# A change to a kernel

A Trainium2 kernel in raw Bass. Each change is traced through the code before it is run; then its result is given, and at the end why.

## The inputs

The reference program's inputs, by name, type and shape:

~~~text
x: float32 [64, 32, 512]
ctx_768: float32 [64, 257, 384]
L0_xattn_Wq: float32 [512, 1024]
L0_xattn_Wk: float32 [384, 1024]
L0_xattn_Wv: float32 [384, 1024]
L0_xattn_Wo: float32 [1024, 512]
L0_xattn_bo: float32 [512]
L0_attn_Wq: float32 [512, 1024]
L0_attn_Wk: float32 [512, 1024]
L0_attn_Wv: float32 [512, 1024]
L0_attn_Wo: float32 [1024, 512]
L0_attn_rel_bias_emb: float32 [32, 16]
L0_ffn_clip_x: float32 [1]
L0_ffn_clip_down: float32 [1]
L0_ffn_w_gate: float32 [1408, 512]
L0_ffn_w_up: float32 [1408, 512]
L0_ffn_w_down: float32 [512, 1408]
~~~

## The kernel

This version passes the check below. Parts that the changes do not touch are left out, as marked.

~~~python
from contextlib import ExitStack
import concourse.bass as bass
import numpy as np
from concourse import mybir
ALU = mybir.AluOpType
ACT = mybir.ActivationFunctionType
F32 = mybir.dt.float32
F32R = mybir.dt.float32r
BF16 = mybir.dt.bfloat16
I32 = mybir.dt.int32
AX_X = mybir.AxisListType.X
P = 128
EPS = 1e-5
RSQRT_SEED = 0x5F3759DF
ROUND = 1.5 * 2.0 ** 23
BUCKETS = 32
class Places:
    def __init__(self, nc, at):
        self.nc, self.at, self.end, self.where = nc, at, nc.sbuf_usable_end, {}
    def __call__(self, name, shape, dtype):
        size = int(np.prod(shape[1:])) * mybir.dt.size(dtype)
        self.where[name] = self.at
        t = self.nc.alloc_sbuf_tensor_at(name, shape, dtype, offset=self.at)
        self.at += -(-size // 32) * 32
        assert self.at <= self.end, (name, self.at, self.end)
        return t
def cross_units(last):
    u = []
    def pT(b):
        return [(("PT", b, 0), "t1"), (("PT", b, 1), "t0"), (("PL", b), "t1")]
    def pv(b, m):
        return [(("PV", b, m), ("o0", "o1")[(b * 3 + m + 1) % 2])]
    def qk(i):
        banks = (("s0", "s1"), ("q0", "q1"))[i % 2]
        return [(("QK", i // 3, i % 3, par), banks[par]) for par in range(2)] if not last else []
    def ct(b, c):
        return [(("CT", b + 1, c), ("t0", "t1")[c % 2])] if not (last and b == 3) else []
    def q(n):
        return [(("Q", n), ("q0", "q1")[n])] if not last else []
    for b in range(4):
        before = b > 0
# ... lines 42 to 59 left out
    half, exact = BUCKETS // 2, BUCKETS // 4
# ... lines 61 to 70 left out
def self_units(first=False, last=False, weights=False):
    ahead = [(("XT2",), "o1"), (("Q2", 0), "o0"), (("Q2", 1), "o1"), (("K2", 0), "q0"), (("K2", 1), "q1")]
    if first:
        return ahead
    u = [(("SC", par), ("s0", "s1")[par]) for par in range(2)]
    u += [(("V2", 0), "q0"), (("V2", 1), "q1")]
    u += ahead if not last else []
    u += [(("A2", 0), "s0"), (("A2", 1), "s1")]
    u += [(("GUT",), "t1")] if weights else []
    u.append((("WO2",), "t0"))
    return u
def x_units():
    return [(("XQ", 0), "q0"), (("XQ", 1), "q1")]
def gate_up_units(last=False):
    u = [((w, i), (("s0", "s1"), ("o0", "o1"))[w == "U"][i % 2]) for i in range(11) for w in "GU"]
    return u + [(("DT", 0), "t0"), (("DT", 1), "t1")] + (x_units() if not last else [])
def down_units():
    u = [(("ROW",), "s0")]
    for n in range(4):
        u += [(("DN", n, m), (("q0", "q1", "t0", "t1"), ("s0", "s1", "o0", "o1"))[n % 2][m]) for m in range(4)]
    return u
def numbered(units):
    seen, out = {}, {}
    for unit, bank in units:
        out[unit] = (bank, seen.get(bank, 0))
        seen[bank] = seen.get(bank, 0) + 1
    return out, seen
def build_kernel(nc, x, ctx_768, Wq, Wk, Wv, Wo, bo, a_Wq, a_Wk, a_Wv, a_Wo, rel_emb, clip_x, clip_down,
                 w_gate, w_up, w_down, out):
    NB, SQ, D = x.shape
    SK, DC = ctx_768.shape[1:]
    INNER = Wq.shape[1]
    HEADS, DH = 16, 64
    assert INNER == HEADS * DH and SQ == 32 and SK == 2 * P + 1
    TOK = NB * SQ
    TILES = TOK // P
    KD, KC, KI = D // P, DC // P, INNER // P
    SKP = SK + 1
    QSCALE = 1.0 / 8.0
    HID = w_gate.shape[0]
    FC = HID // P
    NCH = TOK // 512
# ... lines 113 to 118 left out
    with ctx:
        def sem(name):
            return ctx.enter_context(nc.semaphore(name))
        BANKS = ["s0", "s1", "t0", "t1", "o0", "o1", "q0", "q1"]
        bank = {b: ctx.enter_context(nc.psum_tensor(f"psum_{b}", [P, 512], F32)) for b in BANKS}
# ... lines 124 to 136 left out
        lnw = sb("lnw", [P, 16], F32)
        tiny = sb("tiny", [P, 16], F32)
        clips = sb("clips", [P, 2], F32)
        xmax = sb("xmax", [P, TILES], F32)
        PHASES, X_BUFS = sb.at, sb.where["x_ln"]
# ... lines 142 to 168 left out
        TOP = top.at
# ... lines 170 to 172 left out
        KPB = P // BUCKETS
        w2q = sb("w2q", [P, KD, INNER], F32)
        w2k = sb("w2k", [P, KD, INNER], F32)
        FFN = sb.at
        w2_raw, w2_low, w2_high = {"q": w2q, "k": w2k}, {}, {}
        def two_parts(name, shape):
            w2_raw[name] = nc.alloc_sbuf_tensor_at(f"w2{name}_raw", shape, F32, offset=sb.at)
            w2_low[name] = sb(f"w2{name}_low", shape, F32R)
        two_parts("v", [P, KD, INNER])
        two_parts("o", [P, KI, D])
        w2_high["v"] = sb("w2v_high", [P, KD, INNER], F32R)
        bias = sb("bias", [P, HEADS, SQ], F32)
        xnT2 = sb("xnT2", [P, KD, P], F32)
        xnT2_part = sb("xnT2_part", [P, 2, KD, P], F32R)
        assert all(FFN + (n + 1) * FC * 512 * 4 <= sb.at + (n + 2) * 4 * D * 4 for n in range(NCH - 1))
        xn3_all = sb("xn3_all", [P, TILES, D], F32)
        w2_high["o"] = sb("w2o_high", [P, KI, D], F32R)
        qT2 = sb("qT2", [P, KI, P], F32)
# ... lines 191 to 205 left out
        sb = Places(nc, FFN)
        h_all = sb("h_all", [P, NCH, FC, 512], F32)
        wdT = sb("wdT", [P, FC, D], BF16)
        xqT = sb("xqT", [P, KD, TOK], BF16)
        hq = [sb(f"hq{i}", [P, FC, 512], BF16) for i in range(2)]
        row = sb("row", [P, D], F32)
        gu_scale = sb("gu_scale", [P, 2 * FC], F32)
        hmax = sb("hmax", [P, NCH, FC], F32)
        down = sb("down", [P, 4], F32)
        down_scale = sb("down_scale", [P, NCH], F32)
        assert sb.at <= TOP and KD == NCH
        spare = Places(nc, sb.where["hq0"])
        wd_stage = spare("wd_stage", [P, HID], F32)
        wd_nat = spare("wd_nat", [P, HID], BF16)
        x_stage = spare("x_stage", [P, 4, D], F32)
        xq_nat = spare("xq_nat", [P, 4, D], BF16)
        assert spare.at <= sb.where["row"]
# ... lines 223 to 260 left out
        s_pd = sem("probs_in_blocks")
        s_x3 = sem("x_normed_for_ffn")
        s_raw = sem("gate_up_rows_loaded")
        s_wclamp = sem("gate_up_clamped")
        s_wround = sem("gate_up_rounded")
        s_down_raw = sem("down_rows_loaded")
        s_dclamp = sem("down_clamped_above")
        s_dmin = sem("down_clamped_below")
        s_dround = sem("down_rounded")
        s_xclamp = sem("x_clamped")
        s_xround = sem("x_rounded")
        s_hclamp = sem("hidden_clamped")
        s_hround = sem("hidden_rounded")
        s_seen = sem("bank_seen")
        s_clip = sem("clips_loaded")
        s_step3 = sem("vector_step_ffn")
        s_sig = sem("clip_exponentials")
        s_amax = sem("own_max_ready")
        s_amax_all = sem("max_over_partitions")
        s_wide = sem("down_scales_wide")
        s_o = sem("output_tile_ready")
        s_store = [sem(f"output_stored{m}") for m in range(4)]
        s_gu = sem("gate_up_scales_ready")
        s_hmax = sem("hidden_max_ready")
        MAIN, PER = numbered(cross_units(False))
        LAST, _ = numbered(cross_units(True))
# ... lines 287 to 292 left out
        FIRST, BEFORE = numbered(first)
        def uses(unit, t, last=False):
            if t is None:
                return FIRST[unit]
            b, n = (LAST if last else MAIN)[unit]
            return b, t * PER[b] + (BEFORE.get(b, 0) + n)
        def split_only(units):
            return numbered([u for u in units if u[0][0] in ("CT", "PT", "QK", "RT", "W")])
        MAIN_SPLIT, PER_SPLIT = split_only(cross_units(False))
        LAST_SPLIT, _ = split_only(cross_units(True))
        FIRST_SPLIT, BEFORE_SPLIT = split_only(first)
        def splits(unit, t, last=False):
            if t is None:
                return FIRST_SPLIT[unit][1]
            b, n = (LAST_SPLIT if last else MAIN_SPLIT)[unit]
            return t * PER_SPLIT[b] + (BEFORE_SPLIT.get(b, 0) + n)
        def total(*lists):
            out = {b: 0 for b in BANKS}
            for units, times in lists:
                for b, n in numbered(units)[1].items():
                    out[b] += n * times
            return out
        class Stage:
            def __init__(self, start, sections):
                self.sections, self.end = {}, dict(start)
                for name, units, t0, turns in sections:
                    places, per = numbered(units)[0], total((units, 1))
                    at = {b: self.end[b] - per[b] * t0 for b in BANKS}
                    self.sections[name] = (places, per, at)
                    self.end = {b: self.end[b] + per[b] * turns for b in BANKS}
            def __call__(self, unit, t=0, section="first"):
                places, _, _ = self.sections[section]
                b, n = places[unit]
                return b, self.before(b, t, section, n)
            def before(self, b, t, section, n=0):
                _, per, at = self.sections[section]
                return per[b] * t + (at[b] + n)
# ... lines 330 to 334 left out
        U3 = Stage(U2.end, [("first", x_units(), 0, 1),
                            ("loop", gate_up_units(), 0, NCH - 1),
                            ("last", gate_up_units(last=True), NCH - 1, 1),
                            ("down", down_units(), 0, 1)])
        def flat(ap):
            return ap.rearrange("p k n -> p (k n)")
        def empty(pe, place):
            b, n = place
            pe.wait_ge(drained[b], n + 1)
            return bank[b], filled[b]
        def full(eng, place):
            b, n = place
            eng.wait_ge(filled[b], n + 1)
            return bank[b], drained[b]
        def taken(eng, place):
            b, n = place
            eng.wait_ge(drained[b], n + 2)
        def pe_begin(pe, unit, t, last):
            b, n = uses(unit, t, last)
            pe.wait_ge(drained[b], n + 1)
            return bank[b], b
        def pe_xT(pe, t, last=False):
            pe.wait_ge(s_xn, 1 if t is None else t + 2)
            ps, b = pe_begin(pe, ("XT",), t, last)
            for k in range(KD):
                i = pe.transpose(ps[:, k * P:(k + 1) * P], x_nrm[:, k * P:(k + 1) * P], ident[:])
            i.then_inc(filled[b], 1)
        def drained_wait(eng, unit, t, last=False):
            b, n = uses(unit, t, last)
            eng.wait_ge(drained[b], n + 2)
        def pe_q(pe, t, n, last=False):
            if n == 0:
                drained_wait(pe, ("XT",), t)
            ps, b = pe_begin(pe, ("Q", n), t, last)
            for j in range(4):
                for k in range(KD):
                    i = pe.matmul(ps[:, j * P:(j + 1) * P], wq[:, k, (4 * n + j) * P:(4 * n + j + 1) * P],
                                  xnT[:, k, :], start=k == 0, stop=k == KD - 1)
            i.then_inc(filled[b], 1)
        def pe_qk(pe, t, gp, c):
            drained_wait(pe, ("Q", gp), t)
            ps = [pe_begin(pe, ("QK", gp, c, par), t, False) for par in range(2)]
            for h4 in range(4):
                for par in range(2):
                    r = slice(64 * par, 64 * par + 64)
                    i = pe.matmul(ps[par][0][:, h4 * P:(h4 + 1) * P], wkT[r, 4 * gp + h4, c * P:(c + 1) * P],
                                  qT[r, 4 * gp + h4, :], start=True, stop=True)
                    if h4 == 3:
                        i.then_inc(filled[ps[par][1]], 1)
        def pe_ctxT(pe, t, b, chunks=range(KC)):
            for c in chunks:
                ps, bk = pe_begin(pe, ("CT", b, c), t, False)
                for k in range(2):
                    m = pe.transpose(ps[:, k * P:(k + 1) * P], c_raw[:, k, c * P:(c + 1) * P], ident[:])
                m.then_inc(filled[bk], 1)
# ... lines 390 to 407 left out
        def pe_probsT(pe, t, b, last):
            pe.wait_ge(s_prob, 4 * t + (b + 1))
            for k in range(2):
                ps, bk = pe_begin(pe, ("PT", b, k), t, last)
                for rg in range(4):
                    i = pe.transpose(ps[:, rg * P:(rg + 1) * P], probs[b % 2][:, rg, k * P:(k + 1) * P], ident[:])
                i.then_inc(filled[bk], 1)
        def pe_probs_last(pe, t, b, last):
            ps, bk = pe_begin(pe, ("PL", b), t, last)
            for rg in range(4):
                i = pe.transpose(ps[:, rg * P:(rg + 1) * P], probs[b % 2][:, rg, 2 * P:SK].to_broadcast([P, P]), ident[:])
            i.then_inc(filled[bk], 1)
# ... lines 420 to 445 left out
        def pe_wo(pe, t, last):
            pe.wait_ge(s_wo_parts, 2)
            ps, bk = pe_begin(pe, ("WO",), t, last)
            for k in range(KI):
                if k % 4 == 0:
                    drained_wait(pe, ("W", k // 4), t, last)
                for a, w in ((aT_high, wo_high), (aT_high, wo_low), (aT_low, wo_high)):
                    i = pe.matmul(ps[:], a[:, k, :], w[:, k, :], start=k == 0 and a is aT_high and w is wo_high,
                                  stop=k == KI - 1 and a is aT_low)
            i.then_inc(filled[bk], 1)
# ... lines 456 to 494 left out
        def wait_ctx(eng, t, b):
            eng.wait_ge(s_ctx, 64 * t + 16 * (b + 1))
        def act_take(act, unit, t, out, in_, last=False, split=False, **kw):
            b, n = uses(unit, t, last)
            act.wait_ge(filled[b], n + 1)
            nc.scalar.activation(out, in_(bank[b]), ACT.Copy, **kw).then_inc((copied if split else drained)[b], 1)
            if not split:
                pass
        def cols(n):
            return lambda ps: ps[:, 0:n]
        def act_qk(act, t, gp, c, par):
            rg = 2 * gp + par
            act_split(act, ("QK", gp, c, par), t,
                      qk[:, 0, rg, c, :, :].rearrange("p b (h q) -> p h b q", h=4),
                      lambda ps: ps[:].rearrange("p (h b q) -> p h b q", h=4, b=4))
        def act_split(act, unit, t, out, in_, last=False):
            b, n = uses(unit, t, last)
            act.wait_ge(filled[b], n + 1)
            nc.scalar.activation(out, in_(bank[b]), ACT.Copy).then_inc(copied[b], 1)
        def act_probsT(act, t, b, last):
            for k in range(2):
                act_split(act, ("PT", b, k), t, pT[:, 0, k, :], cols(512), last)
        def act_probs_last(act, t, b, last):
            if b:
                drained_wait(act, ("PV", b - 1, 2), t, last)
            act_take(act, ("PL", b), t, p_last[:], cols(512), last)
        def act_ctxT(act, t, b, chunks):
            for c in chunks:
                act_split(act, ("CT", b, c), t, cT[b % 2][:, 0, c, 0:2 * P], cols(2 * P))
        def act_cross_tile(act, t, last=False):
            def exp(b, rg):
                bk, n = uses(("S", b, rg), t, last)
                act.wait_ge(s_max, 16 * t + (4 * b + rg + 1))
                nc.scalar.activation(probs[b % 2][:, rg, 0:SK], bank[bk][:, 0:SK], ACT.Exp, bias=nmax[:, rg:rg + 1],
                                     accum_out=den[:, rg:rg + 1]).then_inc(drained[bk], 1)
            def take_q(n):
                if not last:
                    act_take(act, ("Q", n), t, qT[:, 4 * n:4 * (n + 1), :].rearrange("p k n -> p (k n)"), cols(512),
                             scale=QSCALE)
# ... lines 534 to 562 left out
        def dve_low(dve, unit, t, out, high, in_, last=False):
            b, n = uses(unit, t, last)
            dve.wait_ge(copied[b], splits(unit, t, last) + 1)
            nc.vector.tensor_tensor(out, in_(bank[b]), high.bitcast(F32), ALU.subtract).then_inc(drained[b], 1)
        def dve_qk(dve, t, gp, c, par):
            rg = 2 * gp + par
            v = [qk[:, part, rg, c, :, :].rearrange("p b (h q) -> p h b q", h=4) for part in range(2)]
            dve_low(dve, ("QK", gp, c, par), t, v[1], v[0], lambda ps: ps[:].rearrange("p (h b q) -> p h b q", h=4, b=4))
        def dve_last_key(b, batch):
            later = remT[:, :, :, b:]
            one = later[:, :, :, batch:batch + 1] if isinstance(batch, int) else later[:, :, :, bass.ds(batch, 1)]
            nc.vector.tensor_scalar(cT[b % 2][:, :, :, 2 * P:SK], one.bitcast(F32), 1.0, None, ALU.mult)
        def dve_last_scalars(b, batch):
            later = remT[:, :, :, b:].bitcast(F32)
            high, low = (later[:, part, :, batch:batch + 1] if isinstance(batch, int) else
                         later[:, part, :, bass.ds(batch, 1)] for part in range(2))
            nc.vector.tensor_tensor(c_last[:, b % 2, :].rearrange("p (c a) -> p c a", a=1), high, low,
                                    ALU.add).then_inc(s_last, 1)
        class Chain:
            def __init__(self, dve, done, counter=s_dve):
                self.dve, self.done, self.n, self.counter = dve, done, 0, counter
            def step(self, ins):
                ins.then_inc(self.counter, 1)
                self.n += 1
            def link(self, ins):
                self.step(ins)
                self.dve.wait_ge(self.counter, self.done + self.n)
        LN_STEPS = 19
        def dve_norm_tile(dve, done, wait, source=x_ln, out=x_nrm, ready=s_xn):
            ch = Chain(dve, done)
            V = nc.vector
# ... lines 594 to 604 left out
        def rsqrt(ch, var, y, half, r, eps):
            V = nc.vector
# ... lines 607 to 618 left out
        DVE_STEPS = LN_STEPS + 16 + 16
        def dve_cross_tile(dve, t, norm_later=True, last=False):
# ... lines 621 to 623 left out
            def norm(b, rg):
                bk, k = uses(("S", b, rg), t, last)
                dve.wait_ge(drained[bk], k + 2)
                nc.vector.reciprocal(rden[:, rg:rg + 1], den[:, rg:rg + 1]).then_inc(s_dve, 1)
                n[0] += 1
                dve.wait_ge(s_dve, done + n[0])
                nc.vector.tensor_scalar(probs[b % 2][:, rg, 0:SK], probs[b % 2][:, rg, 0:SK], rden[:, rg:rg + 1], None,
                                        ALU.mult).then_inc(s_dve, 1)
                n[0] += 1
            def probsT_low(b, k):
                dve_low(dve, ("PT", b, k), t, pT[:, 1, k, :], pT[:, 0, k, :], cols(512), last)
            def attended(b, m):
                if m == 0:
                    drained_wait(dve, ("PL", b), t, last)
                    dve.wait_ge(s_last, 4 * t + (b + 1))
                bk, k = uses(("PV", b, m), t, last)
                dve.wait_ge(filled[bk], k + 1)
                nc.vector.scalar_tensor_tensor(oT[:, m, :, b, :], p_last[:].rearrange("p (s q) -> p s q", q=SQ),
                                               c_last[:, b % 2, m:m + 1], bank[bk][:].rearrange("p (s q) -> p s q", q=SQ),
                                               ALU.mult, ALU.add).then_inc(drained[bk], 1)
# ... lines 644 to 694 left out
            dve.wait_ge(s_out, 16 * t + 16)
            nc.vector.tensor_tensor(x_out[:], bank[bk][:], x_res[:], ALU.add).then_inc(drained[bk], 1)
            assert n[0] == DVE_STEPS - (0 if norm_later else LN_STEPS), n[0]
        def pool_split(pool, t, b, step):
# ... lines 699 to 702 left out
            G = nc.gpsimd
# ... lines 704 to 713 left out
        def pool_cross_tile(pool, t, last=False):
            for b in range(4):
                if not (last and b == 3):
                    pool_split(pool, t, b + 1, 8 * t + (3 + 2 * b))
                if b == 2:
                    pool.wait_ge(s_xres, 16 * t + 16)
                    nc.gpsimd.tensor_tensor(x_res[:], x_res[:], bo_all[:], ALU.add).then_inc(s_xb, 1)
        def load_ctx(sp, batch, ahead):
            later = ctx_768[ahead:, :, :]
            keys = later[batch:batch + 1, :, :] if isinstance(batch, int) else later[bass.ds(batch, 1), :, :]
            sp.dma_start(c_raw[:], keys[:, 0:2 * P, :].rearrange("a (k p) d -> p (a k) d", p=P)).then_inc(s_ctx, 16)
        def rows(ap, t, ahead=0):
            later = ap[ahead * P:, :]
            return later[t * P:(t + 1) * P, :] if isinstance(t, int) else later[bass.ds(t * P, P), :]
        def load_w2(sp, name):
            src = dict(q=a_Wq, k=a_Wk, v=a_Wv, o=a_Wo)[name]
            sp.dma_start(w2_raw[name][:], src.rearrange("(k p) n -> p k n", p=P)).then_inc(s_w2[name], 16)
# ... lines 731 to 745 left out
        PARTS = ((0, 0), (0, 1), (1, 0))
        def at(t, section):
            return (0, "first") if t is None else (t, section)
        def pe_project(pe, place, w, n):
            ps, done = empty(pe, place)
            for j in range(4):
                for k in range(KD):
                    i = pe.matmul(ps[:, j * P:(j + 1) * P], w[:, k, (4 * n + j) * P:(4 * n + j + 1) * P],
                                  xnT2[:, k, :], start=k == 0, stop=k == KD - 1)
            i.then_inc(done, 1)
        def pe_self_x(pe, t, section=None):
            pe.wait_ge(s_xn, TILES + 1 if t is None else t + (TILES + 2))
            ps, done = empty(pe, U2(("XT2",), *at(t, section)))
            for k in range(KD):
                i = pe.transpose(ps[:, k * P:(k + 1) * P], x_nrm[:, k * P:(k + 1) * P], ident[:])
            i.then_inc(done, 1)
        def pe_self_q(pe, t, section=None):
            pe.wait_ge(s_xcopy, 1 if t is None else t + 2)
            for n in range(2):
                pe_project(pe, U2(("Q2", n), *at(t, section)), w2q, n)
        def pe_self_k(pe, t, section=None):
            for n in range(2):
                pe_project(pe, U2(("K2", n), *at(t, section)), w2k, n)
        def pe_self_tile(pe, t, section):
# ... lines 770 to 772 left out
            places = [empty(pe, U2(("SC", par), t, section)) for par in range(2)]
            pe.sem_inc(s_seen, 1)
            for j in range(KI):
                for par in range(2):
# ... lines 777 to 826 left out
        def act_copy(act, place, out, rows_=None):
            ps, free = full(act, place)
            nc.scalar.activation(out, ps[:] if rows_ is None else rows_(ps), ACT.Copy).then_inc(free, 1)
        def act_first(act, place, out, ready):
            ps, _ = full(act, place)
            nc.scalar.activation(out, ps[:], ACT.Copy).then_inc(ready, 1)
        def act_self_x(act, t, section=None):
            act_first(act, U2(("XT2",), *at(t, section)), flat(xnT2[:]), s_xcopy)
        def act_self_x_high(act, t, section=None):
            act_copy(act, U2(("XT2",), *at(t, section)), flat(xnT2_part[:, 0, :, :]))
        def act_self_q(act, t, section=None):
            for n in range(2):
                act_copy(act, U2(("Q2", n), *at(t, section)), flat(qT2[:, 4 * n:4 * n + 4, :]))
        def act_self_k(act, t, section=None):
            for n in range(2):
                act_copy(act, U2(("K2", n), *at(t, section)), flat(kT2[:, 4 * n:4 * n + 4, :]))
        def halves(ap):
            n = ap.shape[1] // 2
            return ap[:, 0:n, :], ap[:, n:, :]
        def act_weight(act, name):
            act.wait_ge(s_w2[name], 16)
            for raw_, high in zip(halves(w2_raw[name]), halves(w2_high[name])):
                nc.scalar.activation(high, raw_, ACT.Copy).then_inc(s_whigh, 1)
        def act_self_tile(act, t, section):
            last = section == "last"
# ... lines 852 to 861 left out
            if section == "weights":
                act.wait_ge(s_wclamp, 2 * t + 2)
                nc.scalar.activation(w_nat[:], w_stage[:], ACT.Copy, bias=-ROUND).then_inc(s_wround, 1)
            if not last:
                act_self_k(act, t, section)
# ... lines 867 to 869 left out
        SELF_STEPS = 5 + 2 * LN_STEPS
        DVE_AT2 = DVE_END1 + LN_STEPS + LN_STEPS
        WEIGHT_STEPS = 6
        DVE_END2 = DVE_AT2 + SELF_STEPS * TILES - 2 * LN_STEPS + FC * WEIGHT_STEPS
        def dve_self_tile(dve, t, section, norm_later=True):
            last = section == "last"
            before = 0 if section == "weights" else FC * WEIGHT_STEPS
            steps = SELF_STEPS + (WEIGHT_STEPS if section == "weights" else 0)
            ch = Chain(dve, steps * t + (DVE_AT2 + before - (LN_STEPS if last else 0)))
            V = nc.vector
            for par in range(2):
                ps, free = full(dve, U2(("SC", par), t, section))
                heads = slice(par, HEADS, 2)
                V.tensor_tensor(pr2[:, heads, :], ps[:, 0:KI * SQ].rearrange("p (h k) -> p h k", k=SQ), bias[:, heads, :],
                                ALU.add).then_inc(free, 1)
            for par in range(2):
                taken(dve, U2(("SC", par), t, section))
            ch.link(V.tensor_reduce(mx2[:], pr2[:], AX_X, ALU.max))
            V.tensor_tensor(pr2[:], pr2[:], mx2[:].rearrange("p (h a) -> p h a", a=1).to_broadcast([P, HEADS, SQ]),
                            ALU.subtract).then_inc(s_shift, 1)
# ... lines 890 to 910 left out
            if section == "weights":
                ps, free = full(dve, U2(("GUT",), t, section))
                V.tensor_scalar(wguT[:, :, :, bass.ds(t * P, P)].rearrange("p w k n -> p (w k) n"), bf16_blocks(ps, 2 * D),
                                1.0, None, ALU.mult).then_inc(free, 1)
            ps, free = full(dve, U2(("WO2",), t, section))
            dve.wait_ge(s_xres, 16 * t + 16 * (TILES + 1))
            dve.wait_ge(s_out, 16 * t + 16 * (TILES + 1))
            xn3 = xn3_all[:, bass.ds(t, 1), :].rearrange("p a d -> p (a d)")
            V.tensor_tensor(x_out[:], ps[:], x_res[:], ALU.add).then_inc(free, 1)
            dve_norm_tile(dve, ch.done + ch.n, lambda: taken(dve, U2(("WO2",), t, section)), x_out, xn3, s_x3)
            ch.n += LN_STEPS
            dve.wait_ge(s_x3, t + 1)
            ch.step(V.tensor_reduce(xmax[:, bass.ds(t, 1)], xn3, AX_X, ALU.max, apply_absolute_value=True))
            assert ch.n == steps - (0 if norm_later else LN_STEPS), ch.n
        def clamp(data, inverse, out, link):
            V = nc.vector
            link(V.tensor_scalar(data, data, inverse, 127.0, ALU.mult, ALU.min))
            return V.tensor_scalar(out, data, -128.0, ROUND, ALU.max, ALU.add)
        def dve_gate_up_weights(dve, t, ch):
            V = nc.vector
            dve.wait_ge(s_raw, 32 * t + 32)
            ch.link(V.tensor_reduce(wrow[:, 0:2], w_stage[:], AX_X, ALU.max, apply_absolute_value=True))
            ch.link(V.tensor_scalar(wrow[:, 2:4], wrow[:, 0:2], 1.0 / 127.0, None, ALU.mult))
            ch.step(V.tensor_scalar(gu_wscale[:, :, bass.ds(t, 1)], wrow[:, 2:4].rearrange("p (w a) -> p w a", a=1), 1.0,
                                    None, ALU.mult))
            ch.link(V.reciprocal(wrow[:, 4:6], wrow[:, 2:4]))
            for w in range(2):
                clamp(w_stage[:, w, :], wrow[:, 4 + w:5 + w], w_stage[:, w, :], ch.link).then_inc(s_wclamp, 1)
        def bf16_blocks(ps, width):
            return ps[:].bitcast(BF16)[:, 0:width].rearrange("p (k n) -> p k n", n=P)
        def dve_self_x(dve, t, section=None):
            taken(dve, U2(("XT2",), *at(t, section)))
            nc.vector.tensor_tensor(flat(xnT2_part[:, 1, :, :]), flat(xnT2[:]), flat(xnT2_part[:, 0, :, :]).bitcast(F32),
                                    ALU.subtract).then_inc(s_xlow, 1)
        def dve_weight(dve, name):
            for h in range(2):
                raw_, high, low = (halves(a)[h] for a in (w2_raw[name], w2_high[name], w2_low[name]))
                dve.wait_ge(s_whigh, 2 * "vo".index(name) + h + 1)
                nc.vector.tensor_tensor(low, raw_, high.bitcast(F32), ALU.subtract).then_inc(s_wlow, 1)
        def load_gate_up(sp, t, ahead):
            for w, src in enumerate((w_gate, w_up)):
                sp.dma_start(w_stage[:, w, :], rows(src, t, ahead)).then_inc(s_raw, 16)
        def sp_self_tile(sp, t, section, more_weights=False):
            sp.wait_ge(drained["t0"], U2.before("t0", t, section, 1))
            sp.dma_start(x_res[:], rows(x1_dram, t)).then_inc(s_xres, 16)
            if more_weights:
                sp.wait_ge(s_wround, t + 1)
                load_gate_up(sp, t, 1)
            bk, k = U2(("WO2",), t, section)
            sp.wait_ge(drained[bk], k + 2)
            sp.dma_start(rows(x1_dram, t), x_out[:]).then_inc(s_out, 16)
        PIECES = ((0, 2), (2, 5), (5, 8), (8, FC))
        def tokens(half):
            return slice(2 * half, 2 * half + 2)
        def pe_x(pe, half, n, section, turn):
            pe.wait_ge(s_xround, 2 * turn + (half + 1))
            ps, done = empty(pe, U3(("XQ", half), n, section))
            for k in range(KD):
                for t in range(2):
                    m = pe.transpose(bf16_blocks(ps, 2 * D)[:, 2 * k + t, :], xq_nat[:, 2 * half + t, k * P:(k + 1) * P],
                                     ident16[:])
            m.then_inc(done, 1)
        def pe_gate_up(pe, n, section):
            for b in ("q0", "q1"):
                pe.wait_ge(drained[b], U3.before(b, n, section, 1))
            for i in range(FC):
                for w in range(2):
                    ps, done = empty(pe, U3(("GU"[w], i), n, section))
                    for k in range(KD):
                        m = pe.matmul(ps[:], wguT[:, w, k, i * P:(i + 1) * P], xqT[:, k, bass.ds(n * 512, 512)],
                                      start=k == 0, stop=k == KD - 1)
                    m.then_inc(done, 1)
                if i in (8, 10) and section == "loop":
                    pe_x(pe, i // 2 - 4, n, section, n + 1)
                if i == 10:
                    pe.wait_ge(s_dround, n + 1)
                    for part, chunks in enumerate((range(8), range(8, FC))):
                        ps, done = empty(pe, U3(("DT", part), n, section))
                        for k in chunks:
                            m = pe.transpose(bf16_blocks(ps, 2 * D)[:, k % 8, :], wd_nat[:, k * P:(k + 1) * P], ident16[:])
                        m.then_inc(done, 1)
        def pe_ffn(pe):
            for half in range(2):
                pe_x(pe, half, 0, "first", 0)
            with pe.Fori(0, NCH - 1) as n:
                pe_gate_up(pe, n, "loop")
            pe_gate_up(pe, NCH - 1, "last")
            pe.wait_ge(s_wide, 1)
            ps, done = empty(pe, U3(("ROW",), 0, "down"))
            for c in range(KD):
                m = pe.matmul(ps[:, c * P:(c + 1) * P], sd_wide[:, c, :], ident[:], start=True, stop=True)
            m.then_inc(done, 1)
            for part in range(2):
                taken(pe, U3(("DT", part), NCH - 1, "last"))
            for n in range(NCH):
                banks = [empty(pe, U3(("DN", n, m), 0, "down")) for m in range(4)]
                def products(m, chunks):
                    ps, done = banks[m]
                    for i in chunks:
                        out_ = pe.matmul(ps[:], hq[n % 2][:, i, m * P:(m + 1) * P], wdT[:, i, :], start=i == 0,
                                         stop=i == FC - 1)
                    if chunks[-1] == FC - 1:
                        out_.then_inc(done, 1)
                if n == 0:
                    for p, (i0, i1) in enumerate(PIECES):
                        pe.wait_ge(s_hround, p + 1)
                        for m in range(4):
                            products(m, range(i0, i1))
                else:
                    pe.wait_ge(s_hround, 4 * n + 4)
                    for m in range(4):
                        products(m, range(FC))
        def act_x_round(act, half, turn):
            act.wait_ge(s_xclamp, 2 * turn + (half + 1))
            nc.scalar.activation(xq_nat[:, tokens(half), :], x_stage[:, tokens(half), :], ACT.Copy,
                                 bias=-ROUND).then_inc(s_xround, 1)
        def act_x_take(act, half, n, section, turn):
            ps, free = full(act, U3(("XQ", half), n, section))
            act.sem_inc(s_seen, 1)
            first_token = turn * 512
            later = xqT[:, :, 256 * half:]
            dst = later[:, :, 0:256] if isinstance(turn, int) else later[:, :, bass.ds(first_token, 256)]
            nc.scalar.activation(dst, bf16_blocks(ps, 2 * D).rearrange("p (k t) n -> p k (t n)", t=2),
                                 ACT.Copy).then_inc(free, 1)
        def act_gate_up(act, n, section):
            for i in range(FC):
                empty(act, U3(("U", i), n, section))
                ps, free = full(act, U3(("G", i), n, section))
                nc.scalar.activation(silu[i % 2][:], ps[:], ACT.Silu, scale=gu_scale[:, i:i + 1]).then_inc(free, 1)
                if section == "loop":
                    if i in (6, 8):
                        act_x_round(act, i // 2 - 3, n + 1)
                    if i == 9:
                        act_x_take(act, 0, n, section, n + 1)
            if section == "loop":
                act_x_take(act, 1, n, section, n + 1)
            for part, chunks in enumerate((slice(0, 8), slice(8, FC))):
                ps, free = full(act, U3(("DT", part), n, section))
                act.sem_inc(s_seen, 1)
                nc.scalar.activation(wdT[:, chunks, bass.ds(n * P, P)],
                                     bf16_blocks(ps, 2 * D)[:, 0:chunks.stop - chunks.start, :], ACT.Copy).then_inc(free, 1)
        def act_ffn(act):
            act.wait_ge(s_clip, 32)
            nc.scalar.activation(tiny[:, 0:2], clips[:], ACT.Exp, scale=-1.0).then_inc(s_sig, 1)
            for half in range(2):
                act_x_round(act, half, 0)
            for half in range(2):
                act_x_take(act, half, 0, "first", 0)
            act.wait_ge(s_gu, 1)
            with act.Fori(0, NCH - 1) as n:
                act_gate_up(act, n, "loop")
            act_gate_up(act, NCH - 1, "last")
            act_copy(act, U3(("ROW",), 0, "down"), row[:])
            for n in range(NCH):
                for p, (i0, i1) in enumerate(PIECES):
                    act.wait_ge(s_hclamp, 4 * n + p + 1)
                    if n >= 2 and p == 0:
                        full(act, U3(("DN", n - 2, 3), 0, "down"))
                    nc.scalar.activation(hq[n % 2][:, i0:i1, :], h_all[:, n, i0:i1, :], ACT.Copy,
                                         bias=-ROUND).then_inc(s_hround, 1)
        def dve_x(dve, half, turn, ch):
            later = xn3_all[:, 2 * half:, :]
            data = later[:, 0:2, :] if isinstance(turn, int) else later[:, bass.ds(4 * turn, 2), :]
            clamp(data, tiny[:, 7:8], x_stage[:, tokens(half), :], ch.link).then_inc(s_xclamp, 1)
        def dve_down_scales(dve, n, ch):
            V = nc.vector
            dve.wait_ge(s_down_raw, 16 * n + 16)
            ch.link(V.tensor_reduce(down[:, 0:1], wd_stage[:], AX_X, ALU.max, apply_absolute_value=True))
            ch.link(V.tensor_scalar(down[:, 1:2], down[:, 0:1], 1.0 / 127.0, None, ALU.mult))
            ch.step(V.tensor_scalar(down_scale[:, bass.ds(n, 1)], down[:, 1:2], 1.0, None, ALU.mult))
            ch.link(V.reciprocal(down[:, 2:3], down[:, 1:2]))
        X_STEPS, DOWN_STEPS = 2, 4
        def dve_gate_up(dve, n, section):
            V = nc.vector
            ch = Chain(dve, (X_STEPS + DOWN_STEPS) * n + BEFORE_LOOP3, s_step3)
            def h_of(i):
                return h_all[:, bass.ds(n, 1), i:i + 1, :].rearrange("p a b n -> p (a b n)")
            def h_max(i, count=2):
                taken(dve, U3(("U", i), n, section))
                first = i + 1 - count
                return V.tensor_reduce(hmax[:, bass.ds(n, 1), first:i + 1],
                                       h_all[:, bass.ds(n, 1), first:i + 1, :], AX_X, ALU.max, apply_absolute_value=True)
            for i in range(FC):
                taken(dve, U3(("G", i), n, section))
                ps, free = full(dve, U3(("U", i), n, section))
                V.scalar_tensor_tensor(h_of(i), ps[:], gu_scale[:, FC + i:FC + i + 1], silu[i % 2][:], ALU.mult,
                                       ALU.mult).then_inc(free, 1)
                if i and i % 2 == 0:
                    h_max(i - 1)
                if i == 0:
                    dve_down_scales(dve, n, ch)
                if i == 2:
                    V.tensor_scalar(wd_stage[:], wd_stage[:], down[:, 2:3], 127.0, ALU.mult, ALU.min).then_inc(s_dclamp, 1)
                if i in (4, 6) and section == "loop":
                    dve_x(dve, i // 2 - 2, n + 1, ch)
            h_max(FC - 1, 1).then_inc(s_hmax, 1)
        BEFORE_LOOP3 = 6
        def dve_ffn(dve):
            V = nc.vector
            ch = Chain(dve, 0, s_step3)
            dve.wait_ge(s_dve, DVE_END2)
            V.tensor_reduce(tiny[:, 4:5], xmax[:], AX_X, ALU.max).then_inc(s_amax, 1)
            dve.wait_ge(s_sig, 1)
            ch.link(V.tensor_scalar(tiny[:, 2:4], tiny[:, 0:2], 1.0, None, ALU.add))
            ch.link(V.reciprocal(tiny[:, 2:4], tiny[:, 2:4]))
            dve.wait_ge(s_amax_all, 1)
            ch.link(V.tensor_scalar(tiny[:, 6:7], tiny[:, 5:6], tiny[:, 2:3], 1.0 / 127.0, ALU.mult, ALU.mult))
            ch.link(V.reciprocal(tiny[:, 7:8], tiny[:, 6:7]))
            for half in range(2):
                dve_x(dve, half, 0, ch)
            V.tensor_scalar(gu_scale[:], gu_wscale[:].rearrange("p w c -> p (w c)"), tiny[:, 6:7], None,
                            ALU.mult).then_inc(s_gu, 1)
            dve.wait_ge(s_gu, 1)
            assert ch.n == BEFORE_LOOP3
            with dve.Fori(0, NCH - 1) as n:
                dve_gate_up(dve, n, "loop")
            dve_gate_up(dve, NCH - 1, "last")
            ch = Chain(dve, BEFORE_LOOP3 + (X_STEPS + DOWN_STEPS) * NCH - X_STEPS, s_step3)
            dve.wait_ge(s_hmax, NCH)
            V.tensor_reduce(tiny[:, 8:9], hmax[:].rearrange("p a b -> p (a b)"), AX_X, ALU.max).then_inc(s_amax, 1)
            V.tensor_copy(sd_wide[:], down_scale[:].rearrange("p (c a) -> p c a", a=1).to_broadcast([P, KD, P])).then_inc(s_wide, 1)
            dve.wait_ge(s_amax_all, 2)
            ch.link(V.tensor_scalar(tiny[:, 10:11], tiny[:, 9:10], tiny[:, 3:4], 1.0 / 127.0, ALU.mult, ALU.mult))
            ch.link(V.reciprocal(tiny[:, 11:12], tiny[:, 10:11]))
            def outputs(k):
                for m in range(4):
                    ps, free = full(dve, U3(("DN", k, m), 0, "down"))
                    if k:
                        dve.wait_ge(s_o, 4 * (k - 1) + m + 1)
                    V.tensor_tensor(y_sb[m][:], ps[:], row[:], ALU.mult).then_inc(free, 1)
            for c in range(NCH):
                for i0, i1 in PIECES:
                    data = h_all[:, c, i0:i1, :]
                    clamp(data, tiny[:, 11:12], data, ch.link).then_inc(s_hclamp, 1)
                if c == 0:
                    taken(dve, U3(("ROW",), 0, "down"))
                    ch.link(V.tensor_scalar(row[:], row[:], tiny[:, 10:11], None, ALU.mult))
                else:
                    outputs(c - 1)
            outputs(NCH - 1)
        def pool_ffn(pool):
            G = nc.gpsimd
            pool.wait_ge(s_amax, 1)
            G.partition_all_reduce(tiny[:, 5:6], tiny[:, 4:5], P, bass.bass_isa.ReduceOp.max).then_inc(s_amax_all, 1)
            with pool.Fori(0, NCH) as n:
                pool.wait_ge(s_dclamp, n + 1)
                pool.sem_inc(s_seen, 1)
                G.tensor_scalar(wd_stage[:], wd_stage[:], -128.0, ROUND, ALU.max, ALU.add).then_inc(s_dmin, 1)
                pool.wait_ge(s_dmin, n + 1)
                pool.sem_inc(s_seen, 1)
                G.tensor_scalar(wd_nat[:], wd_stage[:], -ROUND, None, ALU.add).then_inc(s_dround, 1)
            pool.wait_ge(s_amax, 2)
            G.partition_all_reduce(tiny[:, 9:10], tiny[:, 8:9], P, bass.bass_isa.ReduceOp.max).then_inc(s_amax_all, 1)
            pool.wait_ge(s_x2, 16)
            for k in range(NCH):
                for m in range(4):
                    taken(pool, U3(("DN", k, m), 0, "down"))
# ... lines 1168 to 1172 left out
        def sp_ffn(sp):
# ... lines 1174 to 1176 left out
            sp.dma_start(x2_all[:], x1_dram.rearrange("(t p) d -> p t d", p=P)).then_inc(s_x2, 16)
            with sp.Fori(0, NCH - 1) as n:
                sp.wait_ge(s_dround, n + 1)
                sp.dma_start(wd_stage[:], rows(w_down, n, 1)).then_inc(s_down_raw, 16)
            for k in range(NCH):
                for m in range(4):
                    sp.wait_ge(s_o, 4 * k + m + 1)
                    sp.dma_start(rows(out_rows, 4 * k + m), o_sb[m][:]).then_inc(s_store[m], 16)
            for m in range(4):
                sp.wait_ge(s_store[m], 16 * NCH)
        block = ctx.enter_context(nc.Block())
        @block.sync
        def _(sp):
            sp.dma_start(wk_raw[:], Wk.rearrange("(k p) n -> p k n", p=P)).then_inc(s_wk, 16)
            sp.dma_start(x_ln[:], rows(x_rows, 0)).then_inc(s_xln, 16)
            sp.dma_start(rem_rows[:], ctx_768[:, 2 * P:SK, :].rearrange("b k d -> (b k) d")).then_inc(s_rem, 16)
            for i, clip in enumerate((clip_x, clip_down)):
                sp.dma_start(clips[:, i:i + 1], clip.rearrange("(a n) -> a n", a=1).to_broadcast([P, 1])).then_inc(s_clip, 16)
            sp.dma_start(wq[:], Wq.rearrange("(k p) n -> p k n", p=P)).then_inc(s_wq, 16)
# ... lines 1196 to 1224 left out
            def next_x(t):
                sp.wait_ge(s_xn, t + (TILES + 3))
                sp.dma_start(x_ln[:], rows(x1_dram, t, 3)).then_inc(s_xln, 16)
# ... lines 1228 to 1238 left out
        def _(pool):
            G = nc.gpsimd
# ... lines 1241 to 1264 left out
        def _(pe):
            for b in BANKS:
                pe.sem_inc(drained[b], 1)
            pe.wait_ge(s_const, 2)
            pe.wait_ge(s_wk, 16)
# ... lines 1270 to 1313 left out
        def _(act):
# ... lines 1315 to 1322 left out
            for n in range(2):
                act_take(act, ("Q", n), None, qT[:, 4 * n:4 * n + 4, :].rearrange("p k n -> p (k n)"), cols(512), scale=QSCALE)
            for gp in range(2):
                for c in range(KC):
# ... lines 1327 to 1337 left out
            act_self_k(act, None)
            act_copy(act, U2(("BIAS",)), bias[:].rearrange("p h k -> p k h"),
                     lambda ps: ps[:].rearrange("p (k h) -> p k h", h=HEADS))
            act_weight(act, "o")
# ... lines 1342 to 1348 left out
        def _(dve):
            dve.sem_inc(s_out, 16)
            dve.wait_ge(s_const, 2)
            nc.vector.tensor_copy(ident16[:], ident[:]).then_inc(s_id16, 1)
            dve_norm_tile(dve, 0, lambda: dve.wait_ge(s_xln, 16))
            dve_low(dve, ("RT",), None, flat(remT[:, 1, :, :]), flat(remT[:, 0, :, :]), cols(KC * NB))
# ... lines 1355 to 1383 left out
_INS = ['x', 'ctx_768', 'L0_xattn_Wq', 'L0_xattn_Wk', 'L0_xattn_Wv', 'L0_xattn_Wo', 'L0_xattn_bo', 'L0_attn_Wq',
        'L0_attn_Wk', 'L0_attn_Wv', 'L0_attn_Wo', 'L0_attn_rel_bias_emb', 'L0_ffn_clip_x', 'L0_ffn_clip_down',
        'L0_ffn_w_gate', 'L0_ffn_w_up', 'L0_ffn_w_down']
def kernel(**inputs):
# ... lines 1388 to 1393 left out
    for name in _INS:
        a = _np.ascontiguousarray(inputs[name])
        arrays[f"in_{name}_dram"] = a
        args.append(nc.dram_tensor(f"in_{name}_dram", a.shape, _mybir.dt.from_np(a.dtype), kind="ExternalInput").ap())
    shape = inputs['x'].shape
    args.append(nc.dram_tensor("out_0_dram", shape, _mybir.dt.float32, kind="ExternalOutput").ap())
# ... lines 1400 to 1403 left out
~~~

## The check

Each version is built for the chip and then run in the instruction-level simulator with its race detector on. The run must end, and the outputs must be finite and agree with the reference within bounds. A version can fail by a data race, a semaphore race, a deadlock, NaN or inf, wrong values, a read of memory that it has not written, or a refusal by the build. The simulator fills memory that was never written with NaN and refuses most reads of bytes that still belong to an earlier tile.

## Change 1, to the kernel above

~~~diff
--- before.py
+++ after.py
@@ -270,6 +270,8 @@
         s_xclamp = sem("x_clamped")
         s_xround = sem("x_rounded")
         s_hclamp = sem("hidden_clamped")
+        s_hscaled = sem("hidden_scaled")
+        s_xscaled = sem("x_scaled")
         s_hround = sem("hidden_rounded")
         s_seen = sem("bank_seen")
         s_clip = sem("clips_loaded")
@@ -926,6 +928,8 @@
             V = nc.vector
             link(V.tensor_scalar(data, data, inverse, 127.0, ALU.mult, ALU.min))
             return V.tensor_scalar(out, data, -128.0, ROUND, ALU.max, ALU.add)
+        def clamp_rounded(data):
+            return nc.vector.tensor_scalar(data, data, ROUND + 127.0, ROUND - 128.0, ALU.min, ALU.max)
         def dve_gate_up_weights(dve, t, ch):
             V = nc.vector
             dve.wait_ge(s_raw, 32 * t + 32)
@@ -1011,15 +1015,21 @@
                                          stop=i == FC - 1)
                     if chunks[-1] == FC - 1:
                         out_.then_inc(done, 1)
-                if n == 0:
+                if n < 2:
                     for p, (i0, i1) in enumerate(PIECES):
-                        pe.wait_ge(s_hround, p + 1)
+                        pe.wait_ge(s_hround, 4 * n + p + 1)
                         for m in range(4):
                             products(m, range(i0, i1))
                 else:
                     pe.wait_ge(s_hround, 4 * n + 4)
                     for m in range(4):
                         products(m, range(FC))
+        def act_x_scale(act, half, turn):
+            later = xn3_all[:, 2 * half:, :]
+            act.wait_ge(s_xround, 2 * turn + half)
+            act.sem_inc(s_seen, 1)
+            nc.scalar.activation(x_stage[:, tokens(half), :], later[:, bass.ds(4 * turn, 2), :], ACT.Copy,
+                                 scale=tiny[:, 7:8], bias=ROUND).then_inc(s_xscaled, 1)
         def act_x_round(act, half, turn):
             act.wait_ge(s_xclamp, 2 * turn + (half + 1))
             nc.scalar.activation(xq_nat[:, tokens(half), :], x_stage[:, tokens(half), :], ACT.Copy,
@@ -1038,6 +1048,8 @@
                 ps, free = full(act, U3(("G", i), n, section))
                 nc.scalar.activation(silu[i % 2][:], ps[:], ACT.Silu, scale=gu_scale[:, i:i + 1]).then_inc(free, 1)
                 if section == "loop":
+                    if i in (1, 3):
+                        act_x_scale(act, i // 2, n + 1)
                     if i in (6, 8):
                         act_x_round(act, i // 2 - 3, n + 1)
                     if i == 9:
@@ -1061,16 +1073,19 @@
                 act_gate_up(act, n, "loop")
             act_gate_up(act, NCH - 1, "last")
             act_copy(act, U3(("ROW",), 0, "down"), row[:])
+            act.wait_ge(s_step3, HIDDEN_SCALE_AT)
             for n in range(NCH):
                 for p, (i0, i1) in enumerate(PIECES):
+                    if p < 2:
+                        data = h_all[:, n, PIECES[p + 2][0]:PIECES[p + 2][1], :]
+                        nc.scalar.activation(data, data, ACT.Copy, scale=tiny[:, 11:12], bias=ROUND).then_inc(s_hscaled, 1)
                     act.wait_ge(s_hclamp, 4 * n + p + 1)
                     if n >= 2 and p == 0:
                         full(act, U3(("DN", n - 2, 3), 0, "down"))
                     nc.scalar.activation(hq[n % 2][:, i0:i1, :], h_all[:, n, i0:i1, :], ACT.Copy,
                                          bias=-ROUND).then_inc(s_hround, 1)
-        def dve_x(dve, half, turn, ch):
-            later = xn3_all[:, 2 * half:, :]
-            data = later[:, 0:2, :] if isinstance(turn, int) else later[:, bass.ds(4 * turn, 2), :]
+        def dve_x(dve, half, ch):
+            data = xn3_all[:, 2 * half:2 * half + 2, :]
             clamp(data, tiny[:, 7:8], x_stage[:, tokens(half), :], ch.link).then_inc(s_xclamp, 1)
         def dve_down_scales(dve, n, ch):
             V = nc.vector
@@ -1079,10 +1094,10 @@
             ch.link(V.tensor_scalar(down[:, 1:2], down[:, 0:1], 1.0 / 127.0, None, ALU.mult))
             ch.step(V.tensor_scalar(down_scale[:, bass.ds(n, 1)], down[:, 1:2], 1.0, None, ALU.mult))
             ch.link(V.reciprocal(down[:, 2:3], down[:, 1:2]))
-        X_STEPS, DOWN_STEPS = 2, 4
+        DOWN_STEPS = 4
         def dve_gate_up(dve, n, section):
             V = nc.vector
-            ch = Chain(dve, (X_STEPS + DOWN_STEPS) * n + BEFORE_LOOP3, s_step3)
+            ch = Chain(dve, DOWN_STEPS * n + BEFORE_LOOP3, s_step3)
             def h_of(i):
                 return h_all[:, bass.ds(n, 1), i:i + 1, :].rearrange("p a b n -> p (a b n)")
             def h_max(i, count=2):
@@ -1102,9 +1117,12 @@
                 if i == 2:
                     V.tensor_scalar(wd_stage[:], wd_stage[:], down[:, 2:3], 127.0, ALU.mult, ALU.min).then_inc(s_dclamp, 1)
                 if i in (4, 6) and section == "loop":
-                    dve_x(dve, i // 2 - 2, n + 1, ch)
+                    half = i // 2 - 2
+                    dve.wait_ge(s_xscaled, 2 * n + (half + 1))
+                    clamp_rounded(x_stage[:, tokens(half), :]).then_inc(s_xclamp, 1)
             h_max(FC - 1, 1).then_inc(s_hmax, 1)
         BEFORE_LOOP3 = 6
+        HIDDEN_SCALE_AT = BEFORE_LOOP3 + DOWN_STEPS * NCH + 2
         def dve_ffn(dve):
             V = nc.vector
             ch = Chain(dve, 0, s_step3)
@@ -1117,7 +1135,7 @@
             ch.link(V.tensor_scalar(tiny[:, 6:7], tiny[:, 5:6], tiny[:, 2:3], 1.0 / 127.0, ALU.mult, ALU.mult))
             ch.link(V.reciprocal(tiny[:, 7:8], tiny[:, 6:7]))
             for half in range(2):
-                dve_x(dve, half, 0, ch)
+                dve_x(dve, half, ch)
             V.tensor_scalar(gu_scale[:], gu_wscale[:].rearrange("p w c -> p (w c)"), tiny[:, 6:7], None,
                             ALU.mult).then_inc(s_gu, 1)
             dve.wait_ge(s_gu, 1)
@@ -1125,7 +1143,7 @@
             with dve.Fori(0, NCH - 1) as n:
                 dve_gate_up(dve, n, "loop")
             dve_gate_up(dve, NCH - 1, "last")
-            ch = Chain(dve, BEFORE_LOOP3 + (X_STEPS + DOWN_STEPS) * NCH - X_STEPS, s_step3)
+            ch = Chain(dve, BEFORE_LOOP3 + DOWN_STEPS * NCH, s_step3)
             dve.wait_ge(s_hmax, NCH)
             V.tensor_reduce(tiny[:, 8:9], hmax[:].rearrange("p a b -> p (a b)"), AX_X, ALU.max).then_inc(s_amax, 1)
             V.tensor_copy(sd_wide[:], down_scale[:].rearrange("p (c a) -> p c a", a=1).to_broadcast([P, KD, P])).then_inc(s_wide, 1)
@@ -1139,9 +1157,13 @@
                         dve.wait_ge(s_o, 4 * (k - 1) + m + 1)
                     V.tensor_tensor(y_sb[m][:], ps[:], row[:], ALU.mult).then_inc(free, 1)
             for c in range(NCH):
-                for i0, i1 in PIECES:
+                for p, (i0, i1) in enumerate(PIECES):
                     data = h_all[:, c, i0:i1, :]
-                    clamp(data, tiny[:, 11:12], data, ch.link).then_inc(s_hclamp, 1)
+                    if p < 2:
+                        clamp(data, tiny[:, 11:12], data, ch.link).then_inc(s_hclamp, 1)
+                    else:
+                        dve.wait_ge(s_hscaled, 2 * c + p - 1)
+                        clamp_rounded(data).then_inc(s_hclamp, 1)
                 if c == 0:
                     taken(dve, U3(("ROW",), 0, "down"))
                     ch.link(V.tensor_scalar(row[:], row[:], tiny[:, 10:11], None, ALU.mult))
~~~

### Trace

1. The diff, hunk by hunk.
- Two semaphores are added, `s_hscaled` and `s_xscaled`.
- `clamp_rounded(data)` is new: one in-place vector min and max at `ROUND + 127.0` and `ROUND - 128.0`.
- `pe_ffn`: the piecewise branch now covers `n < 2`, with wait `4 * n + p + 1` on `s_hround`.
- `act_x_scale` is new: it waits on `s_xround`, reads `xn3_all` and `tiny[:, 7:8]`, writes `x_stage`, and increments `s_xscaled`.
- `act_gate_up`: in the loop, at `i in (1, 3)`, it calls `act_x_scale(act, i // 2, n + 1)`.
- `act_ffn`: a wait on `s_step3`, then in-place scaling of `h_all` pieces 2 and 3, counted on `s_hscaled`.
- `dve_x` loses its `turn` argument and serves turn 0 only.
- `X_STEPS` goes, and the chain counts in `dve_gate_up` and `dve_ffn` change with it.
- `dve_gate_up` at `i in (4, 6)` waits on `s_xscaled` and calls `clamp_rounded`.
- `dve_ffn` splits its last loop over pieces, with waits on `s_hscaled`.

2. Sizes. `KD == NCH` is asserted. `x_stage` holds 4 token tiles and `x_stage[:, tokens(half), :]` is two of them, so each turn of 512 tokens has two halves. The loop runs n = 0 to NCH - 2, with turn = n + 1.

3. PE branch. For n = 0 the waits are 1 to 4; for n = 1 they are 5 to 8. ACT increments `s_hround` once per piece, in piece order, so count 4n + p + 1 means piece p of n is rounded. `start=i == 0` and `stop=i == FC - 1` still bracket each bank's chain over the ranges. The four DN banks of n are distinct by `down_units`. This closes.

4. Step counts on `s_step3`. Before the loop: two links, two links, then two `dve_x` calls with one link each, which is 6, as `BEFORE_LOOP3` says. Each trip of `dve_gate_up` now steps only in `dve_down_scales`: link, link, step, link, which is 4. `Chain(dve, DOWN_STEPS * n + BEFORE_LOOP3, s_step3)` agrees, and the last section also takes 4. The chain after starts at 6 + 4 NCH, and two links bring `tiny[:, 11:12]` to 6 + 4 NCH + 2, equal to `HIDDEN_SCALE_AT`. These counts close.

5. Operands of `act_x_scale`. Source and destination are F32 in SBUF; the scale is a `[P, 1]` pointer and the bias an immediate, which the Trainium skill's page on the ScalarE activation tables lists as accepted forms. `tiny[:, 7:8]` is written by `ch.link(V.reciprocal(...))` before `s_gu` is incremented, and `act_ffn` has `act.wait_ge(s_gu, 1)` before the loop. The rows of `xn3_all` read at turn 1 start at tile 4; `dve_x` rewrites tiles 0 to 3 only. The reads have a writer and an order.

6. The guard in `act_x_scale`: does `act.wait_ge(s_xround, 2 * turn + half)` match increments that can have happened? The only printed increments of `s_xround` are in `act_x_round`, one per call. Before the loop `act_ffn` calls it for half 0 and half 1 of turn 0, so the count is 2. In `act_gate_up` the next calls come at `i in (6, 8)`.

7. Trip n = 0 on ACT by hand, turn = 1.
- i = 1: half = 1 // 2 = 0; the wait is `s_xround >= 2`. The count is 2 once both rounds finish. It passes, and `s_xscaled` becomes 1.
- i = 3: half = 3 // 2 = 1; the wait is `s_xround >= 3`. The third increment comes from `act_x_round(act, 6 // 2 - 3, 1)` at i = 6.
- That call is issued by the same ACT stream, later in program order.

8. Can anything else supply the third increment? `pe_x` only waits on `s_xround`; DVE, Pool and SP lines printed do not increment it. Left-out parts of `pool_ffn` and `sp_ffn` are not shown, but the semaphore counts rounding instructions, and those are the two `act_x_round` sites. The needed count to protect half 1 of `x_stage` is 2 (round of turn 0, half 1); the wait asks for one more. ACT sits at i = 3 for ever.

9. What follows on the other engines. DVE passes i = 0 to 2, then at i = 3 `taken(dve, U3(("G", i), ...))` needs ACT's Silu of i = 3, which is issued before `act_x_scale`, so it completes. At i = 4 `taken(dve, U3(("G", 4), ...))` needs a Silu that ACT never reaches. PE fills what free banks it has, then waits on `drained`. No engine advances, and SP never reaches its store waits.

10. Could something fail earlier? At i = 1 ACT writes `x_stage` half 0 after `s_xround` reached 2, so its earlier reader has finished. DVE's turn 0 writes of `x_stage` were ordered before those rounds by `s_xclamp`. No race shows before the stall.

11. Remaining places, briefly. The `h_all` scaling touches pieces 2 and 3, DVE's `clamp` touches 0 and 1, and `dve.wait_ge(s_hscaled, 2 * c + p - 1)` gives 1 and 2 for c = 0, matching ACT's order. DVE's `s_xscaled` waits at n = 0 are 1 and 2; the second would never be met either, as a consequence of step 7. The `h_all` part is never reached.

12. Weighing. The wait at i = 3 of trip 0 asks for 3 where ACT itself gives the third increment at i = 6, on every schedule. The forecast is a deadlock in the first trip of the gate and up loop, before any output is stored.

Verdict before the run: it deadlocks (chance of passing: 3 in 100).

### Result

The version deadlocked.

~~~text
DeadlockException: Deadlock detected!
simulate(): machine quiescent with 13 timeline(s) still parked — deadlock:
  Core 0: ACT waits for an instruction of its own.
  The program has branches, so an instruction said to be still to come may never run.
  Core 0: ACT is stuck at I-3822 (EventSemaphore, just before kernel.py:1031): x_rounded (Sem169) is 2 and must be >= 3. ACT I-3852 (Activation, kernel.py:1035) would add 1, but comes 12 instructions after this wait, on the same engine; 1 more instruction would add to it.
  Core 0: PE is stuck at I-2829 (Matmult, kernel.py:984): drained_s0 (Sem116) is 211 and must be >= 212. ACT I-3780 (Activation, kernel.py:1049) adds 1 on each pass of its loop, and ACT is stuck in that loop at I-3822; 14 more instructions would add to it.
  Core 0: PL is stuck at I-567 (EventSemaphore, just before kernel.py:1180): down_clamped_above (Sem165) is 1 and must be >= 2. DVE I-5805 (TensorScalarPtr, kernel.py:1118) adds 1 on each pass of its loop, and DVE is stuck in that loop at I-5821; 1 more instruction would add to it.
  Core 0: SP is stuck at I-6142 (FusedRegOps, just before kernel.py:
~~~

## Trying a fix

Steps 6 to 8 found this: ACT's `x_rounded` is 2 and must be >= 3, while the increment 12 instructions later is `act_x_round` at i = 6. The wait needs only the previous turn's roundings, `2 * turn`, for either half. The SP line is cut.

~~~diff
--- before.py
+++ after.py
@@ -1027,5 +1027,5 @@
         def act_x_scale(act, half, turn):
             later = xn3_all[:, 2 * half:, :]
-            act.wait_ge(s_xround, 2 * turn + half)
+            act.wait_ge(s_xround, 2 * turn)
             act.sem_inc(s_seen, 1)
             nc.scalar.activation(x_stage[:, tokens(half), :], later[:, bass.ds(4 * turn, 2), :], ACT.Copy,
~~~

In trip n, turn is n + 1 and ACT has already issued 2n + 2 roundings, so the wait can be met and still covers both old readers of `x_stage`. `s_xscaled` and `s_xclamp` then advance twice a trip. The remaining risk is a second fault in the `h_all` scaling, which has not yet run; its counts and pieces close, including `HIDDEN_SCALE_AT` at 24 for NCH = 4. Chance of passing: 90 in 100.

The patched version passed the check.

The pass confirms that the mended wait can be met and that the `h_all` scaling, which the deadlock had hidden, also checks out; the patched version was not run on a chip. The patch cures the fault and keeps the whole change. "For either half" is wider than needed: half 0's last reader is done at `2 * turn - 1`, and the patch asks for one more rounding, issued earlier on ACT. No other printed wait needs mending.

## Why change 1 failed

A wait cannot be met by an increment that stands later in the same engine's instruction stream. The rule comes from the engine's program order, and the run bears it out.

Before the change DVE wrote `x_stage`, behind `taken(dve, U3(("G", i), n, section))` at i = 4 and 6. ACT's Silu behind that count follows the previous turn's roundings on ACT, so no wait on `s_xround` was needed.

A chip would hang too, for the same count is never reached; the Trainium skill's page on debugging hangs names unsatisfiable semaphore waits as a cause.

The trace in hindsight. Steps 6 to 8 decided it, and they hold. Step 8 left a doubt about the unprinted parts of `pool_ffn` and `sp_ffn`; the message answers it: it names one ACT instruction and counts one more without naming it, which fits the two `act_x_round` calls in the loop, and it says that ACT waits for an instruction of its own. Step 9's stall of PE on `drained` is confirmed. Step 11's `h_all` order was not reached in the first run; the patched version keeps those lines and passed the check.

To carry over. When an added stage waits on a semaphore that only its own engine increments, count the increments issued before that wait in program order, for each half and the first trip. Where nothing else shows the buffer's previous reader done, the wait must ask for at least that reader's count; in every case it must ask for no more than the number of increments issued before it.
